# A change to a kernel

A Trainium2 kernel in raw Bass. Each change is traced through the code before it is run; then its result is given, and at the end why.

## The inputs

From the reference program:

~~~python
kernel_name = 'mk_gnn_resnorm_d4_gnn_r8_548fa7'
~~~

The reference program's inputs, by name, type and shape:

~~~text
x: float32 [6250, 128]
src: int32 [106250]
dst: int32 [106250]
edge_type_4: int32 [106250]
L0_gnn_W_proj: float32 [128, 128]
L0_gnn_a_src: float32 [1, 4, 32]
L0_gnn_a_tgt: float32 [1, 4, 32]
L0_gnn_bias: float32 [128]
L1_gnn_W_msg: float32 [128, 128]
L1_gnn_W_self: float32 [128, 128]
L1_gnn_b_self: float32 [128]
L1_gnn_gamma: float32 [128]
L1_gnn_beta: float32 [128]
L2_gnn_w_i: float32 [128]
L2_gnn_w_j: float32 [128]
L3_gnn_weight: float32 [5, 128, 128]
L3_gnn_bias: float32 [5, 128]
~~~

## The kernel

This version passes the check below. Parts that the changes do not touch are left out, as marked.

~~~python
import numpy as np
from contextlib import ExitStack
import concourse.bass as bass
from concourse import mybir
FP = mybir.dt.float32
BF = mybir.dt.bfloat16
I32 = mybir.dt.int32
ALU = mybir.AluOpType
ACT = mybir.ActivationFunctionType
AXX = mybir.AxisListType.X
RMAX = bass.bass_isa.ReduceOp.max
ds = bass.ds
P = 128
N = 6250
E = 106250
D = 128
# ... lines 17 to 20 left out
NB = -(-N // P)
NP = NB * P
LAST = N - (NB - 1) * P
U = 8
RING = 4
K = -(-E // (P * U * RING)) * U * RING
GROUPS = K // U
LAPS = K // (U * RING)
FIRST = 3
CHUNKS = LAPS - FIRST
LEFT = CHUNKS * 2
AHEAD = U * RING
TG = -(-K // P)
KP = TG * P
W = 96
GP = P // U
WIDE = NP + W
# ... lines 38 to 61 left out
class Chain:
    def __init__(self, eng, sem, start=0):
        self.eng, self.sem, self.start, self.n = eng, sem, start, 0
    def step(self, ins):
        self.n += 1
        ins.then_inc(self.sem, 1)
        self.eng.wait_ge(self.sem, self.start + self.n)
# ... lines 69 to 71 left out
        self.turned = sem(f"{name}_n_turned")
        self.taken = sem(f"{name}_n_taken")
        self.x_in, self.x_used = sem(f"{name}_n_xin"), sem(f"{name}_n_xused")
        self.chain, self.part_chain = sem(f"{name}_n_chain"), sem(f"{name}_n_pchain")
        self.root_in, self.root_out = sem(f"{name}_n_rin"), sem(f"{name}_n_rout")
        self.inverted, self.scaled = sem(f"{name}_n_inv"), sem(f"{name}_n_scaled")
        self.rows_ready, self.stored = sem(f"{name}_n_rows"), sem(f"{name}_n_stored")
        self.rows_turned, self.copied = sem(f"{name}_n_rturned"), sem(f"{name}_n_copied")
        self.multiplied, self.kept = sem(f"{name}_n_mult"), sem(f"{name}_n_kept")
        self.self_out = sem(f"{name}_n_sout")
        self.parts, self.parts_out = sem(f"{name}_n_parts"), sem(f"{name}_n_pout")
def per(ap, n):
    return ap.unsqueeze(len(ap.shape)).to_broadcast([*ap.shape, n])
def times(ap, n):
    return ap.unsqueeze(1).to_broadcast([ap.shape[0], n, *ap.shape[1:]])
def build(nc, x, xT, src, dst, etype, w_proj, a_src, a_tgt, bias0, w_msgT, w_selfT, b_self,
# ... lines 88 to 90 left out
    with ctx:
        def sb(name, shape, dt=FP):
            return ctx.enter_context(nc.sbuf_tensor(name, shape, dt))
        def sem(name):
            return nc.alloc_semaphore(name=name)
# ... lines 96 to 105 left out
        MASKD = dram("run_mask", (KP * P,), BF)
# ... lines 107 to 113 left out
        T3 = dram("table3", (R * NP, D))
        SPILL = dram("rows_ahead", (GROUPS, P, U * (D + 2)))
        IDX3D = dram("index3", (P, KP), I32)
        RUNS = dram("running_max", ((K + U) * P, D))
# ... lines 118 to 120 left out
        X = XBUF[:, 0:NP].rearrange("p (b f) -> p b f", f=D)
        BIG = sb("BIG", [P, H * WIDE])
        ACC = BIG[:, 0:WIDE]
        HS = BIG[:, WIDE:WIDE + NP].rearrange("p (b f) -> p b f", f=D)
        XB = BIG[:, 2 * WIDE:2 * WIDE + NP].rearrange("p (b f) -> p b f", f=D)
        AGG = XB
# ... lines 127 to 138 left out
        at = 2 * LW
# ... lines 140 to 150 left out
        IDX3 = BIG[:, 4 * WIDE - KP:4 * WIDE].bitcast(I32)
        LO = BIG[:, 3 * WIDE + 9 * P:3 * WIDE + 9 * P + KP]
        RELROW = sb("RELROW", [P, KP])
# ... lines 154 to 168 left out
        BASE = sb("BASE", [1, TG * GP], I32)
# ... lines 170 to 176 left out
        IOTA = sb("IOTA", [P, P])
        IDENT = sb("IDENT", [P, P])
# ... lines 179 to 182 left out
        EPS = sb("EPS", [P, 1])
# ... lines 184 to 188 left out
        HAS = sb("HAS", [P, NB])
        ENDF = sb("ENDF", [P, NB])
        ENDI = sb("ENDI", [P, NB], I32)
# ... lines 192 to 195 left out
        G = sb("G", [P, RING, U, D + H])
        IC = sb("IC", [P, RING * U], I32)
        SEL = sb("SEL", [P, 2, U, W])
# ... lines 199 to 204 left out
        GW = sb("GW", [P, 2, U, D])
# ... lines 206 to 216 left out
        PS = [ctx.enter_context(nc.psum_tensor(f"PS{i}", [P, 512], FP)) for i in range(8)]
# ... lines 218 to 225 left out
        def pass_wait(eng):
            eng.sem_inc(passed, 1)
# ... lines 228 to 247 left out
            order = sb("order", [TG, GP])
# ... lines 249 to 405 left out
        def table0():
# ... lines 407 to 423 left out
            ROWI, STARTI, NEXTI = (BIG[:, at + 16 + i * LB3:at + 16 + (i + 1) * LB3].bitcast(I32) for i in range(3))
# ... lines 425 to 549 left out
        def first_indices(rows, ready):
            a.copy(IC[:], rows[:, 0:AHEAD]).then_inc(ready, RING)
# ... lines 552 to 555 left out
        def gather_group(pool, table, width, b, gathered):
            for u in range(U):
                pool.indirect_dma_start(
                    out=G[:, b, u, 0:width], out_offset=None, in_=table,
                    in_offset=bass.IndirectOffsetOnAxis(
                        ap=IC[:, b * U + u:b * U + u + 1], axis=0)).then_inc(gathered[b], 16)
# ... lines 562 to 588 left out
        def window(eng, reg):
            return eng.snap(reg, min_val=0, max_val=NP)
        def add_window(dve, w, q, sum_chain, before, den_chain=None):
# ... lines 592 to 602 left out
        def load_turn(sp, reg, pss, turn, table, n, placed_rows, terms, row_in, win_in, slots=range(RING)):
# ... lines 604 to 672 left out
        def not_counted(eng):
            return eng.value_load(FLAG[0:1, 8:9], min_val=0, max_val=1) > 0
        def is_counted(eng):
            return eng.value_load(FLAG[0:1, 8:9], min_val=0, max_val=1) < 1
# ... lines 677 to 707 left out
        def turn_rows(pe, S, n, nb, kept=False):
# ... lines 709 to 887 left out
        def edges0():
# ... lines 889 to 983 left out
            STEPS = 7
# ... lines 985 to 1075 left out
                def _(pool):
                    gather_rows(pool, T0, D + H, ic_ready, opened, gathered, rows_used, 0)
# ... lines 1078 to 1240 left out
                def _(sp):
                    with sp.If(out_of_order(sp, 5)):
                        with sp.Fori(0, CHUNKS) as n:
                            load_x(sp, S, n, n * 2)
                        sp.wait_ge(S.x_in, 16 * CHUNKS)
                    sp.nop()
# ... lines 1247 to 1267 left out
                def _(pool):
                    with pool.If(out_of_order(pool, 5)):
                        pool.wait_ge(red_in, 1)
                        g.partition_all_reduce(SC[:, 1:2], SC[:, 0:1], P, RMAX).then_inc(red_out, 1)
                    pool.nop()
# ... lines 1273 to 1305 left out
                def _(sp):
                    whole = NB - 1 - LEFT
                    sp.dma_start(XIN[0:LAST, whole * P:(whole + 1) * P], x[(NB - 1) * P:N]).then_inc(tail, 16)
                    sp.dma_start(rows(XIN, whole),
                                 x[LEFT * P:(NB - 1) * P].rearrange("(b p) f -> p b f", p=P)).then_inc(S.x_in, 16)
                    sp.wait_ge(tail, 16)
# ... lines 1312 to 1421 left out
                def _(pool):
                    with pool.If(not_counted(pool)):
                        gather_rows(pool, T1, D, ic_ready, opened, gathered, pe_done, 2)
                    pool.nop()
# ... lines 1426 to 1543 left out
            def step(l):
                return begins.get(l), begins.get(l - 1), begins.get(l - 2)
# ... lines 1546 to 1788 left out
                def _(pe):
                    start_pe(pe, S)
                    messages(pe, S, 0, nb)
                    turn_rows(pe, S, 0, nb)
                    scores(pe, S, 0, nb)
                @block.gpsimd
                def _(pool):
                    pool.wait_ge(red_in, 1)
                    g.partition_all_reduce(SC[:, 8:10], SC[:, 0:2], P, RMAX).then_inc(red_out, 1)
# ... lines 1798 to 1849 left out
                def _(act):
                    with act.If(act.value_load(FLAG[0:1, 2:3], min_val=0, max_val=1) > 0):
                        with act.Fori(0, K) as tile:
                            act.wait_ge(read, tile + 1)
                            a.copy(IC[:, 0:1], SRC[:, ds(tile, 1)]).then_inc(ic_ready, 1)
                    act.nop()
# ... lines 1856 to 2056 left out
        def edges2v_wide():
# ... lines 2058 to 2064 left out
            STEPS = 6
# ... lines 2066 to 2093 left out
                def _(pool):
                    with pool.If(pool.value_load(FLAG[0:1, 3:4], min_val=0, max_val=1) > 0):
                        gather_rows(pool, V2, 2, ic_ready, opened, gathered, rows_used, 0)
# ... lines 2097 to 2160 left out
        def edges2v_near():
# ... lines 2162 to 2169 left out
            L, STEPS = U * P, 8
            PLACE = GF[:, 0:2 * L].rearrange("p (q u n) -> p q u n", q=2, u=U)
# ... lines 2172 to 2341 left out
        def edges2():
# ... lines 2343 to 2347 left out
            STEPS = 2
            with nc.Block() as block:
                @block.sync
                def _(sp):
                    with sp.If(is_general(sp)):
                        load_weights3(sp, w_in)
                        sp.wait_ge(w_in, 48)
                    sp.nop()
# ... lines 2356 to 2367 left out
                def _(pool):
                    with pool.If(is_general(pool)):
                        gather_rows(pool, T2, D, ic_ready, opened, gathered, pe_done, 2)
                    pool.nop()
# ... lines 2372 to 2426 left out
        def layer2():
# ... lines 2428 to 2440 left out
            L, STEPS, TURNS, PAIRS = U * P, 8, 2, GROUPS // 2
            ESTEPS = 5
            PLACE = BIG[:, WIDE:WIDE + 2 * L].rearrange("p (q u n) -> p q u n", q=2, u=U)
# ... lines 2444 to 2463 left out
            PICKED = 56
# ... lines 2465 to 2529 left out
            with nc.Block() as block:
                @block.sync
                def _(sp):
                    with sp.If(is_streamed(sp)):
# ... lines 2534 to 2539 left out
                        sp.dma_start(LOB[:, 0, :], LOD[0:L].unsqueeze(0).to_broadcast([P, L])).then_inc(lo_in[0], 16)
# ... lines 2541 to 2554 left out
                        sp.wait_ge(S.stored, 32 * CHUNKS + 32)
                    sp.nop()
                def act_sums(act, first, end, fetch0):
                    with act.Fori(first, end) as lap:
                        for h in range(2):
                            turn = lap * 2 + h
                            for b in range(RING):
# ... lines 2562 to 2570 left out
                                for u in range(U):
                                    ins = a.activation(PLACE[:, q, u, :],
                                                       PS[3 + 2 * q + u // 4][:, (u % 4) * P:(u % 4 + 1) * P],
                                                       ACT.Copy, scale=WE[:, q, u, 0:1])
                                ins.then_inc(place_copied, 1)
# ... lines 2576 to 2611 left out
                def gather_turns(pool, first, end, table, width):
                    with pool.Fori(first, end) as turn:
                        for b in range(RING):
                            pool.wait_ge(ic_ready, edge(turn, b) + 1)
                            pool.wait_ge(kept_rows[b], turn * 16 + 16)
                            pass_wait(pool)
                            for u in range(U):
                                pool.indirect_dma_start(
                                    out=GS[:, b, u, 0:width], out_offset=None, in_=table,
                                    in_offset=bass.IndirectOffsetOnAxis(
                                        ap=IC[:, b * U + u:b * U + u + 1], axis=0)).then_inc(gathered[b], 16)
                @block.gpsimd
                def _(pool):
                    with pool.If(is_streamed(pool)):
                        gather_turns(pool, 0, PICKED // RING, T2, D)
                        gather_turns(pool, PICKED // RING, LAPS, T2C, C)
                    pool.nop()
# ... lines 2629 to 2638 left out
                def pe_group(pe, turn, b):
# ... lines 2640 to 2644 left out
                    pe.wait_ge(sel_ready, i + 1)
                    pe.wait_ge(landed[b], turn * 16 + 16)
                    pe.wait_ge(added, i + 1)
# ... lines 2648 to 2710 left out
                def place_hot(dve, count, q):
                    dve.wait_ge(lo_in[q], count)
                    v.tensor_scalar(LOT[:, q, :], LOB[:, q, :], PART[:, 0:1], None, ALU.is_equal).then_inc(lo_hot, 1)
                def dve_group(dve, regs, turn, b):
                    i, q = edge(turn, b), b % 2
                    k, k8 = i * U, (i + 1) * U
                    picked = i < PICKED
# ... lines 2718 to 2734 left out
                    v.tensor_tensor(SEL[:, q], SEL[:, q], per(WEP[:, q], W), ALU.mult).then_inc(sel_ready, 1)
# ... lines 2736 to 2738 left out
                    dve.sem_inc(added, 1)
# ... lines 2740 to 2753 left out
                def _(dve):
                    regs = [dve.alloc_register(f"y_base{q}") for q in range(2)]
                    with dve.If(is_streamed(dve)):
                        ce = Chain(dve, zeroed)
                        v.memset(ACC[:], 0.0).then_inc(acc_chain, 1)
# ... lines 2759 to 2774 left out
                        dve.sem_inc(added, 1)
# ... lines 2776 to 2826 left out
        def again2():
            S = Node(sem, "a2")
            with nc.Block() as block:
                @block.sync
                def _(sp):
                    with sp.If(is_general(sp)):
# ... lines 2833 to 2835 left out
                        sp.wait_ge(S.stored, 32 * CHUNKS + 32)
                    sp.nop()
                @block.scalar
                def _(act):
                    with act.If(is_general(act)):
                        start_acts(act, S)
                        with act.Fori(0, CHUNKS) as n:
                            copy_sums(act, S, n, n * 2, 2, False)
                            root(act, S, n + 1, 2)
                            write_rows(act, S, n, n * 2, 2, X, False)
# ... lines 2846 to 2848 left out
                def _(pe):
                    with pe.If(is_general(pe)):
                        start_pe(pe, S)
                        with pe.Fori(0, CHUNKS) as n:
# ... lines 2853 to 2857 left out
                def _(dve):
                    with dve.If(is_general(dve)):
                        start_dve(dve, S)
                        dve.sem_inc(S.kept, 1)
                        with dve.Fori(0, CHUNKS) as n:
# ... lines 2863 to 2866 left out
        def rest2():
            S = Node(sem, "r2")
            idx_in = sem("r2_idx")
            nb = NB - LEFT
            with nc.Block() as block:
                @block.sync
                def _(sp):
                    sp.dma_start(IDX3, IDX3D).then_inc(idx_in, 16)
                    sp.sem_inc(S.stored, 32)
                    store_rows3(sp, S, 0, LEFT, nb)
                    sp.wait_ge(S.stored, 32 + 16 * nb)
                    sp.wait_ge(idx_in, 16)
                @block.scalar
                def _(act):
                    start_acts(act, S)
                    copy_sums(act, S, 0, LEFT, nb, False)
                    root(act, S, 1, nb)
                    write_rows(act, S, 0, LEFT, nb, X, False)
                    copy_turned(act, S, 0, nb)
                @block.tensor
                def _(pe):
                    start_pe(pe, S)
                    turn_sums(pe, S, 0, nb, False)
                    turn_rows(pe, S, 0, nb)
                    relations(pe, S, 0, nb)
                @block.vector
                def _(dve):
                    start_dve(dve, S)
                    dve.sem_inc(S.kept, 1)
                    mix_weighted(dve, S, 0, LEFT, nb)
                    scales(dve, S, 1, 0, nb)
                    keep_relations(dve, S, 0, LEFT, nb)
        def edges3():
            ic_ready, turned, scanned = sem("e3_ic"), sem("e3_turned"), sem("e3_scanned")
            back, copied, zeroed = sem("e3_back"), sem("e3_copied"), sem("e3_zeroed")
            gathered = [sem(f"e3_gathered{b}") for b in range(RING)]
            mask_in, stored = [sem("e3_mask0"), sem("e3_mask1")], [sem("e3_stored0"), sem("e3_stored1")]
            chain = sem("e3_chain")
            L = U * P
            MB = BIG[:, 3 * WIDE:3 * WIDE + L].bitcast(BF).rearrange("p (q e) -> p q e", q=2)
            RM = GW[:].rearrange("p q u f -> p q (u f)")
            RB = BIG[:, 3 * WIDE + L:3 * WIDE + 3 * L].rearrange("p (q u f) -> p q u f", q=2, u=U)
            groups_out = RUNS.rearrange("(i u p) f -> p i u f", u=U, p=P)
# ... lines 2910 to 2956 stand in the diff
                                           RM[:, q, u * P:(u + 1) * P], IDENT[:])
# ... lines 2958 to 2999 stand in the diff
            got = [sem(f"f_got{c}") for c in range(-(-NB // 4))]
            chain, root_in, root_out, scaled = sem("f_chain"), sem("f_rin"), sem("f_rout"), sem("f_scaled")
            inverted, written, stored = sem("f_inverted"), sem("f_written"), sem("f_stored")
            MO = GF[:, 0:NB * 8].rearrange("p (b f) -> p b f", f=8)
            B6 = GF[:, NB * 8:NB * 14].rearrange("p (b f) -> p b f", f=6)
            parts = [(c, c * 4, min(NB, c * 4 + 4)) for c in range(len(got))]
# ... lines 3006 to 3015 stand in the diff
                    dve.wait_ge(inverted, c + 1)
                    v.scalar_tensor_tensor(MO[:, b0:b1, 3], MO[:, b0:b1, 4], -1.0, MO[:, b0:b1, 2], ALU.mult,
# ... lines 3018 to 3073 stand in the diff
            nc.all_engine_barrier()
def kernel(x, src, dst, edge_type_4, L0_gnn_W_proj, L0_gnn_a_src, L0_gnn_a_tgt, L0_gnn_bias, L1_gnn_W_msg,
           L1_gnn_W_self, L1_gnn_b_self, L1_gnn_gamma, L1_gnn_beta, L2_gnn_w_i, L2_gnn_w_j, L3_gnn_weight,
           L3_gnn_bias):
    import concourse.bacc as bacc
    from concourse.bass_utils import run_bass_kernel_spmd
    x = np.asarray(x)
    row = lambda y: np.asarray(y).reshape(1, -1)
    arrays = {
        "x": x, "xT": x.T, "src": src, "dst": dst, "etype": edge_type_4, "w_proj": L0_gnn_W_proj,
        "a_src": row(L0_gnn_a_src), "a_tgt": row(L0_gnn_a_tgt), "bias0": row(L0_gnn_bias),
        "w_msgT": np.asarray(L1_gnn_W_msg).T, "w_selfT": np.asarray(L1_gnn_W_self).T, "b_self": row(L1_gnn_b_self),
        "gamma": row(L1_gnn_gamma), "beta": row(L1_gnn_beta), "w_i": row(L2_gnn_w_i).T, "w_j": row(L2_gnn_w_j).T,
# ... lines 3087 to 3092 left out
    args["out"] = nc.dram_tensor("out", (N, D), FP, kind="ExternalOutput").ap()
    build(nc, **args)
    return run_bass_kernel_spmd(nc, [arrays], core_ids=[0]).results[0]["out"]
~~~

## The check

Each version is built for the chip and then run in the instruction-level simulator with its race detector on. The run must end, and the outputs must be finite and agree with the reference within bounds. A version can fail by a data race, a semaphore race, a deadlock, NaN or inf, wrong values, a read of memory that it has not written, or a refusal by the build. The simulator fills memory that was never written with NaN and refuses most reads of bytes that still belong to an earlier tile.

## Change 1, to the kernel above

~~~diff
--- before.py
+++ after.py
@@ -2910,47 +2910,53 @@
             with nc.Block() as block:
                 @block.scalar
                 def _(act):
-                    first_indices(IDX3, ic_ready)
-                    act.sem_inc(copied, 2)
-                    with act.Fori(0, LAPS) as turn:
-                        for b in range(RING):
-                            i, q = turn * RING + b, 1 - b % 2
-                            k = act.snap(turn * AHEAD + (b * U + AHEAD), min_val=AHEAD, max_val=K + AHEAD - U)
-                            act.wait_ge(turned, i + 1)
-                            a.copy(IC[:, b * U:(b + 1) * U], IDX3[:, ds(k, U)]).then_inc(ic_ready, 1)
-                            act.wait_ge(back, i + 2)
-                            act.wait_ge(stored[q], (turn * 2 + b // 2) * 16 + 16)
-                            a.copy(RB[:, q, 0:4, :], PS[4 + 2 * q][:].rearrange("p (u f) -> p u f", u=4))
-                            a.copy(RB[:, q, 4:8, :], PS[5 + 2 * q][:].rearrange("p (u f) -> p u f", u=4)).then_inc(copied, 1)
-                    act.wait_ge(back, GROUPS + 2)
-                    act.wait_ge(stored[1], (LAPS * 2) * 16 + 16)
-                    a.copy(RB[:, 1, 0:4, :], PS[6][:].rearrange("p (u f) -> p u f", u=4))
-                    a.copy(RB[:, 1, 4:8, :], PS[7][:].rearrange("p (u f) -> p u f", u=4)).then_inc(copied, 1)
+                    with act.If(not_counted(act)):
+                        first_indices(IDX3, ic_ready)
+                        act.sem_inc(copied, 2)
+                        with act.Fori(0, LAPS) as turn:
+                            for b in range(RING):
+                                i, q = turn * RING + b, 1 - b % 2
+                                k = act.snap(turn * AHEAD + (b * U + AHEAD), min_val=AHEAD, max_val=K + AHEAD - U)
+                                act.wait_ge(turned, i + 1)
+                                a.copy(IC[:, b * U:(b + 1) * U], IDX3[:, ds(k, U)]).then_inc(ic_ready, 1)
+                                act.wait_ge(back, i + 2)
+                                act.wait_ge(stored[q], (turn * 2 + b // 2) * 16 + 16)
+                                a.copy(RB[:, q, 0:4, :], PS[4 + 2 * q][:].rearrange("p (u f) -> p u f", u=4))
+                                a.copy(RB[:, q, 4:8, :], PS[5 + 2 * q][:].rearrange("p (u f) -> p u f", u=4)).then_inc(copied, 1)
+                        act.wait_ge(back, GROUPS + 2)
+                        act.wait_ge(stored[1], (LAPS * 2) * 16 + 16)
+                        a.copy(RB[:, 1, 0:4, :], PS[6][:].rearrange("p (u f) -> p u f", u=4))
+                        a.copy(RB[:, 1, 4:8, :], PS[7][:].rearrange("p (u f) -> p u f", u=4)).then_inc(copied, 1)
+                    act.nop()
                 @block.gpsimd
                 def _(pool):
-                    with pool.Fori(0, LAPS) as turn:
-                        for b in range(RING):
-                            pool.wait_ge(ic_ready, turn * RING + b + 1)
-                            pass_wait(pool)
-                            gather_group(pool, T3, D, b, gathered)
+                    with pool.If(not_counted(pool)):
+                        with pool.Fori(0, LAPS) as turn:
+                            for b in range(RING):
+                                pool.wait_ge(ic_ready, turn * RING + b + 1)
+                                pass_wait(pool)
+                                gather_group(pool, T3, D, b, gathered)
+                    pool.nop()
                 @block.sync
                 def _(sp):
-                    sp.sem_inc(stored[0], 16)
-                    sp.sem_inc(stored[1], 16)
-                    sp.wait_ge(zeroed, 1)
-                    with sp.Fori(0, LAPS) as turn:
-                        for b in range(RING):
-                            i, q = turn * RING + b, 1 - b % 2
-                            sp.wait_ge(scanned, i + 1)
-                            sp.dma_start(MB[:, b % 2, :], MASKD[ds(turn * (RING * L) + b * L, L)].unsqueeze(0)
-                                         .to_broadcast([P, L])).then_inc(mask_in[b % 2], 16)
-                            sp.wait_ge(copied, i + 3)
-                            sp.dma_start(groups_out[:, ds(i, 1), :, :].rearrange("p i u f -> p (i u) f"),
-                                         RB[:, q]).then_inc(stored[q], 16)
-                    sp.wait_ge(copied, GROUPS + 3)
-                    sp.dma_start(groups_out[:, GROUPS, :, :], RB[:, 1]).then_inc(stored[1], 16)
-                    sp.wait_ge(stored[0], LAPS * 2 * 16 + 16)
-                    sp.wait_ge(stored[1], LAPS * 2 * 16 + 32)
+                    with sp.If(not_counted(sp)):
+                        sp.sem_inc(stored[0], 16)
+                        sp.sem_inc(stored[1], 16)
+                        sp.wait_ge(zeroed, 1)
+                        with sp.Fori(0, LAPS) as turn:
+                            for b in range(RING):
+                                i, q = turn * RING + b, 1 - b % 2
+                                sp.wait_ge(scanned, i + 1)
+                                sp.dma_start(MB[:, b % 2, :], MASKD[ds(turn * (RING * L) + b * L, L)].unsqueeze(0)
+                                             .to_broadcast([P, L])).then_inc(mask_in[b % 2], 16)
+                                sp.wait_ge(copied, i + 3)
+                                sp.dma_start(groups_out[:, ds(i, 1), :, :].rearrange("p i u f -> p (i u) f"),
+                                             RB[:, q]).then_inc(stored[q], 16)
+                        sp.wait_ge(copied, GROUPS + 3)
+                        sp.dma_start(groups_out[:, GROUPS, :, :], RB[:, 1]).then_inc(stored[1], 16)
+                        sp.wait_ge(stored[0], LAPS * 2 * 16 + 16)
+                        sp.wait_ge(stored[1], LAPS * 2 * 16 + 32)
+                    sp.nop()
                 def turn_back(pe, q):
                     for u in range(U):
                         last = t.transpose(PS[4 + 2 * q + u // 4][:, (u % 4) * P:(u % 4 + 1) * P],
@@ -2958,42 +2964,46 @@
                     last.then_inc(back, 1)
                 @block.tensor
                 def _(pe):
-                    pe.sem_inc(back, 1)
-                    with pe.Fori(0, LAPS) as turn:
-                        for b in range(RING):
-                            i, q = turn * RING + b, b % 2
-                            pe.wait_ge(gathered[b], turn * (16 * U) + 16 * U)
-                            pe.wait_ge(scanned, i + 1)
-                            for u in range(U):
-                                last = t.transpose(PS[2 * q + u // 4][:, (u % 4) * P:(u % 4 + 1) * P],
-                                                   G[:, b, u, 0:D], IDENT[:])
-                            last.then_inc(turned, 1)
-                            pe.wait_ge(scanned, i + 2)
-                            pe.wait_ge(copied, i + 1)
-                            turn_back(pe, 1 - q)
-                    pe.wait_ge(scanned, GROUPS + 2)
-                    pe.wait_ge(copied, GROUPS + 1)
-                    turn_back(pe, 1)
+                    with pe.If(not_counted(pe)):
+                        pe.sem_inc(back, 1)
+                        with pe.Fori(0, LAPS) as turn:
+                            for b in range(RING):
+                                i, q = turn * RING + b, b % 2
+                                pe.wait_ge(gathered[b], turn * (16 * U) + 16 * U)
+                                pe.wait_ge(scanned, i + 1)
+                                for u in range(U):
+                                    last = t.transpose(PS[2 * q + u // 4][:, (u % 4) * P:(u % 4 + 1) * P],
+                                                       G[:, b, u, 0:D], IDENT[:])
+                                last.then_inc(turned, 1)
+                                pe.wait_ge(scanned, i + 2)
+                                pe.wait_ge(copied, i + 1)
+                                turn_back(pe, 1 - q)
+                        pe.wait_ge(scanned, GROUPS + 2)
+                        pe.wait_ge(copied, GROUPS + 1)
+                        turn_back(pe, 1)
+                    pe.nop()
                 @block.vector
                 def _(dve):
-                    v.memset(GW[:], 0.0).then_inc(chain, 1)
-                    dve.wait_ge(chain, 1)
-                    dve.sem_inc(scanned, 2)
-                    dve.sem_inc(zeroed, 1)
-                    with dve.Fori(0, LAPS) as turn:
-                        for b in range(RING):
-                            i, q = turn * RING + b, b % 2
-                            dve.wait_ge(turned, i + 1)
-                            dve.wait_ge(mask_in[q], (turn * 2 + b // 2) * 16 + 16)
-                            dve.wait_ge(back, i + 1)
-                            for h in range(2):
-                                before = RM[:, 1 - q, L - 1:L] if h == 0 else RM[:, q, L // 2 - 1:L // 2]
-                                dve.wait_ge(chain, i * 2 + h + 1)
-                                v.tensor_tensor_scan(RM[:, q, h * 512:(h + 1) * 512],
-                                                     MB[:, q, h * 512:(h + 1) * 512], PS[2 * q + h][:],
-                                                     before, ALU.min, ALU.max).then_inc(chain, 1)
-                            dve.wait_ge(chain, i * 2 + 3)
-                            dve.sem_inc(scanned, 1)
+                    with dve.If(not_counted(dve)):
+                        v.memset(GW[:], 0.0).then_inc(chain, 1)
+                        dve.wait_ge(chain, 1)
+                        dve.sem_inc(scanned, 2)
+                        dve.sem_inc(zeroed, 1)
+                        with dve.Fori(0, LAPS) as turn:
+                            for b in range(RING):
+                                i, q = turn * RING + b, b % 2
+                                dve.wait_ge(turned, i + 1)
+                                dve.wait_ge(mask_in[q], (turn * 2 + b // 2) * 16 + 16)
+                                dve.wait_ge(back, i + 1)
+                                for h in range(2):
+                                    before = RM[:, 1 - q, L - 1:L] if h == 0 else RM[:, q, L // 2 - 1:L // 2]
+                                    dve.wait_ge(chain, i * 2 + h + 1)
+                                    v.tensor_tensor_scan(RM[:, q, h * 512:(h + 1) * 512],
+                                                         MB[:, q, h * 512:(h + 1) * 512], PS[2 * q + h][:],
+                                                         before, ALU.min, ALU.max).then_inc(chain, 1)
+                                dve.wait_ge(chain, i * 2 + 3)
+                                dve.sem_inc(scanned, 1)
+                    dve.nop()
         def rows(ap, nb):
             return ap[:, 0:nb * P].rearrange("p (b f) -> p b f", f=D)
         def finish():
@@ -3006,10 +3016,12 @@
             with nc.Block() as block:
                 @block.gpsimd
                 def _(pool):
-                    for blk in range(NB):
-                        pool.indirect_dma_start(out=AGG[:, blk, :], out_offset=None, in_=RUNS,
-                                                in_offset=bass.IndirectOffsetOnAxis(ap=ENDI[:, blk:blk + 1], axis=0)
-                                                ).then_inc(got[blk // 4], 16)
+                    with pool.If(not_counted(pool)):
+                        for blk in range(NB):
+                            pool.indirect_dma_start(out=AGG[:, blk, :], out_offset=None, in_=RUNS,
+                                                    in_offset=bass.IndirectOffsetOnAxis(ap=ENDI[:, blk:blk + 1], axis=0)
+                                                    ).then_inc(got[blk // 4], 16)
+                    pool.nop()
                 def scale_part(dve, c, b0, b1):
                     dve.wait_ge(root_out, c + 1)
                     v.reciprocal(MO[:, b0:b1, 2], MO[:, b0:b1, 2]).then_inc(inverted, 1)
@@ -3018,56 +3030,297 @@
                                            ALU.mult).then_inc(scaled, 1)
                 @block.vector
                 def _(dve):
-                    ch = Chain(dve, chain)
-                    for c, b0, b1 in parts:
-                        A, Y = AGG[:, b0:b1, :], X[:, b0:b1, :]
-                        dve.wait_ge(got[c], 16 * (b1 - b0))
-                        ch.step(v.tensor_tensor(A, A, per(HAS[:, b0:b1], D), ALU.mult))
-                        ch.step(v.tensor_tensor(A, A, HS[:, b0:b1, :], ALU.add))
-                        ch.step(v.tensor_tensor(Y, Y, A, ALU.add))
-                        for blk in range(b0, b1):
-                            ins = v.bn_stats(B6[:, blk, :], X[:, blk, :])
-                        ch.step(ins)
-                        for blk in range(b0, b1):
-                            ins = v.bn_aggr(MO[:, blk, 4:6], B6[:, blk, :])
-                        ins.then_inc(root_in, 1)
-                        if c:
-                            scale_part(dve, *parts[c - 1])
-                    scale_part(dve, *parts[-1])
+                    with dve.If(not_counted(dve)):
+                        ch = Chain(dve, chain)
+                        for c, b0, b1 in parts:
+                            A, Y = AGG[:, b0:b1, :], X[:, b0:b1, :]
+                            dve.wait_ge(got[c], 16 * (b1 - b0))
+                            ch.step(v.tensor_tensor(A, A, per(HAS[:, b0:b1], D), ALU.mult))
+                            ch.step(v.tensor_tensor(A, A, HS[:, b0:b1, :], ALU.add))
+                            ch.step(v.tensor_tensor(Y, Y, A, ALU.add))
+                            for blk in range(b0, b1):
+                                ins = v.bn_stats(B6[:, blk, :], X[:, blk, :])
+                            ch.step(ins)
+                            for blk in range(b0, b1):
+                                ins = v.bn_aggr(MO[:, blk, 4:6], B6[:, blk, :])
+                            ins.then_inc(root_in, 1)
+                            if c:
+                                scale_part(dve, *parts[c - 1])
+                        scale_part(dve, *parts[-1])
+                    dve.nop()
                 @block.scalar
                 def _(act):
-                    for c, b0, b1 in parts:
-                        act.wait_ge(root_in, c + 1)
-                        a.activation(MO[:, b0:b1, 2], MO[:, b0:b1, 5], ACT.Sqrt, bias=EPS[:]).then_inc(root_out, 1)
-                        if c:
-                            act.wait_ge(scaled, c)
-                            _, p0, p1 = parts[c - 1]
-                            for blk in range(p0, p1):
-                                ins = a.activation(X[:, blk, :], X[:, blk, :], ACT.Identity, bias=MO[:, blk, 3:4],
-                                                   scale=MO[:, blk, 2:3])
-                            ins.then_inc(written, 1)
-                    act.wait_ge(scaled, len(parts))
-                    _, p0, p1 = parts[-1]
-                    for blk in range(p0, p1):
+                    with act.If(not_counted(act)):
+                        for c, b0, b1 in parts:
+                            act.wait_ge(root_in, c + 1)
+                            a.activation(MO[:, b0:b1, 2], MO[:, b0:b1, 5], ACT.Sqrt, bias=EPS[:]).then_inc(root_out, 1)
+                            if c:
+                                act.wait_ge(scaled, c)
+                                _, p0, p1 = parts[c - 1]
+                                for blk in range(p0, p1):
+                                    ins = a.activation(X[:, blk, :], X[:, blk, :], ACT.Identity, bias=MO[:, blk, 3:4],
+                                                       scale=MO[:, blk, 2:3])
+                                ins.then_inc(written, 1)
+                        act.wait_ge(scaled, len(parts))
+                        _, p0, p1 = parts[-1]
+                        for blk in range(p0, p1):
+                            ins = a.activation(X[:, blk, :], X[:, blk, :], ACT.Identity, bias=MO[:, blk, 3:4],
+                                               scale=MO[:, blk, 2:3])
+                        ins.then_inc(written, 1)
+                    act.nop()
+                @block.sync
+                def _(sp):
+                    with sp.If(not_counted(sp)):
+                        for c, b0, b1 in parts:
+                            sp.wait_ge(written, c + 1)
+                            if b1 < NB:
+                                sp.dma_start(out[b0 * P:b1 * P].rearrange("(b p) f -> p b f", p=P),
+                                             X[:, b0:b1, :]).then_inc(stored, 16)
+                            else:
+                                if b1 - 1 > b0:
+                                    sp.dma_start(out[b0 * P:(NB - 1) * P].rearrange("(b p) f -> p b f", p=P),
+                                                 X[:, b0:NB - 1, :]).then_inc(stored, 16)
+                                    sp.wait_ge(stored, 16 * c + 16)
+                                sp.dma_start(out[(NB - 1) * P:N], X[0:LAST, NB - 1, :]).then_inc(stored, 16)
+                        sp.wait_ge(stored, 16 * len(parts) + (16 if (NB - 1) % 4 else 0))
+                    sp.nop()
+        def edges3_ends():
+            ic_ready, turned, scanned, back = sem("e4_ic"), sem("e4_turned"), sem("e4_scanned"), sem("e4_back")
+            copied, sel_ready, picked, added = sem("e4_copied"), sem("e4_sel"), sem("e4_picked"), sem("e4_added")
+            gathered = [sem(f"e4_gathered{b}") for b in range(RING)]
+            mask_in, ends_in = [sem("e4_mask0"), sem("e4_mask1")], sem("e4_endsin")
+            zeroed, chain, end_chain, ends_ready = sem("e4_zeroed"), sem("e4_chain"), sem("e4_echain"), sem("e4_ends")
+            ends_turned = sem("e4_eturned")
+            sums_turned, taken, node_chain = sem("e4_sums"), sem("e4_taken"), sem("e4_nchain")
+            root_in, root_out, inverted = sem("e4_rin"), sem("e4_rout"), sem("e4_inv")
+            scaled, written, stored = sem("e4_scaled"), sem("e4_written"), sem("e4_stored")
+            L = U * P
+            MB = BIG[:, 3 * WIDE:3 * WIDE + L].bitcast(BF).rearrange("p (q e) -> p q e", q=2)
+            RM = GW[:].rearrange("p q u f -> p q (u f)")
+            RB = BIG[:, 3 * WIDE + L:3 * WIDE + 3 * L].rearrange("p (q u f) -> p q u f", q=2, u=U)
+            at = 2 * WIDE
+            NEXT = BIG[:, at:at + KP // 2].bitcast(BF).rearrange("p (g e) -> p g e", e=P)
+            at += KP // 2
+            ENDROW = BIG[:, at:at + KP]
+            at += KP
+            ENDREL = BIG[:, at:at + KP]
+            at += KP
+            MO = BIG[:, at:at + NB * 8].rearrange("p (b f) -> p b f", f=8)
+            at += NB * 8
+            B6 = BIG[:, at:at + NB * 6].rearrange("p (b f) -> p b f", f=6)
+            FULL, REST = K // P, K % P
+            events = [(2 * n, 2) for n in range(CHUNKS)] + [(LEFT, NB - LEFT)]
+            def event(i, later):
+                n = (i - later) // RING - FIRST
+                return n if (i - later) % RING == 0 and 0 <= n < CHUNKS else None
+            with nc.Block() as block:
+                def load_mask(sp, i):
+                    if i >= 2:
+                        sp.wait_ge(scanned, i - 1)
+                    sp.dma_start(MB[:, i % 2, :], MASKD[i * L:(i + 1) * L].unsqueeze(0)
+                                 .to_broadcast([P, L])).then_inc(mask_in[i % 2], 16)
+                def store_out(sp, n):
+                    b0, nb = events[n]
+                    sp.wait_ge(written, n + 1)
+                    if b0 + nb < NB:
+                        sp.dma_start(out[b0 * P:(b0 + nb) * P].rearrange("(b p) f -> p b f", p=P),
+                                     X[:, b0:b0 + nb, :]).then_inc(stored, 16)
+                    else:
+                        sp.dma_start(out[b0 * P:(NB - 1) * P].rearrange("(b p) f -> p b f", p=P),
+                                     X[:, b0:NB - 1, :]).then_inc(stored, 16)
+                        sp.dma_start(out[(NB - 1) * P:N], X[0:LAST, NB - 1, :]).then_inc(stored, 16)
+                @block.sync
+                def _(sp):
+                    with sp.If(is_counted(sp)):
+                        sp.dma_start(NEXT[:, 0:FULL, :], MASKD[1:1 + FULL * P * P]
+                                     .rearrange("(g p e) -> p g e", p=P, e=P)).then_inc(ends_in, 16)
+                        sp.dma_start(NEXT[0:REST, FULL, :], MASKD[1 + FULL * P * P:1 + K * P]
+                                     .rearrange("(p e) -> p e", e=P)).then_inc(ends_in, 16)
+                        for i in range(GROUPS):
+                            load_mask(sp, i)
+                            n = event(i, 3)
+                            if n is not None:
+                                store_out(sp, n)
+                        store_out(sp, CHUNKS - 1)
+                        store_out(sp, CHUNKS)
+                        sp.wait_ge(stored, 16 * len(events) + 16)
+                    sp.nop()
+                @block.gpsimd
+                def _(pool):
+                    with pool.If(is_counted(pool)):
+                        with pool.Fori(0, LAPS) as turn:
+                            for b in range(RING):
+                                pool.wait_ge(ic_ready, turn * RING + b + 1)
+                                pass_wait(pool)
+                                gather_group(pool, T3, D, b, gathered)
+                    pool.nop()
+                def spread(act, n):
+                    b0, nb = events[n]
+                    act.wait_ge(root_in, n + 1)
+                    a.activation(MO[:, b0:b0 + nb, 2], MO[:, b0:b0 + nb, 5], ACT.Sqrt, bias=EPS[:]).then_inc(root_out, 1)
+                def write_out(act, n):
+                    b0, nb = events[n]
+                    act.wait_ge(scaled, n + 1)
+                    for blk in range(b0, b0 + nb):
                         ins = a.activation(X[:, blk, :], X[:, blk, :], ACT.Identity, bias=MO[:, blk, 3:4],
                                            scale=MO[:, blk, 2:3])
                     ins.then_inc(written, 1)
-                @block.sync
-                def _(sp):
-                    for c, b0, b1 in parts:
-                        sp.wait_ge(written, c + 1)
-                        if b1 < NB:
-                            sp.dma_start(out[b0 * P:b1 * P].rearrange("(b p) f -> p b f", p=P),
-                                         X[:, b0:b1, :]).then_inc(stored, 16)
-                        else:
-                            if b1 - 1 > b0:
-                                sp.dma_start(out[b0 * P:(NB - 1) * P].rearrange("(b p) f -> p b f", p=P),
-                                             X[:, b0:NB - 1, :]).then_inc(stored, 16)
-                                sp.wait_ge(stored, 16 * c + 16)
-                            sp.dma_start(out[(NB - 1) * P:N], X[0:LAST, NB - 1, :]).then_inc(stored, 16)
-                    sp.wait_ge(stored, 16 * len(parts) + (16 if (NB - 1) % 4 else 0))
+                def copy_back(act, i):
+                    q = i % 2
+                    act.wait_ge(back, i + 1)
+                    if i >= 2:
+                        act.wait_ge(picked, i - 1)
+                    a.copy(RB[:, q, 0:4, :], PS[4][:].rearrange("p (u f) -> p u f", u=4))
+                    a.copy(RB[:, q, 4:8, :], PS[5][:].rearrange("p (u f) -> p u f", u=4)).then_inc(copied, 1)
+                @block.scalar
+                def _(act):
+                    with act.If(is_counted(act)):
+                        first_indices(IDX3, ic_ready)
+                        for i in range(GROUPS + 1):
+                            if i < GROUPS:
+                                b = i % RING
+                                act.wait_ge(turned, i + 1)
+                                a.copy(IC[:, b * U:(b + 1) * U],
+                                       IDX3[:, (i + RING) * U:(i + RING + 1) * U]).then_inc(ic_ready, 1)
+                            if i >= 1:
+                                copy_back(act, i - 1)
+                            if event(i, 1) is not None:
+                                spread(act, event(i, 1))
+                            if event(i, 2) is not None:
+                                write_out(act, event(i, 2))
+                        spread(act, CHUNKS)
+                        write_out(act, CHUNKS)
+                    act.nop()
+                def turn_in(pe, i):
+                    b, q = i % RING, i % 2
+                    pe.wait_ge(gathered[b], i // RING * (16 * U) + 16 * U)
+                    if i >= 2:
+                        pe.wait_ge(scanned, i - 1)
+                    for u in range(U):
+                        last = t.transpose(PS[2 * q + u // 4][:, (u % 4) * P:(u % 4 + 1) * P], G[:, b, u, 0:D], IDENT[:])
+                    last.then_inc(turned, 1)
+                def turn_back(pe, i):
+                    q = i % 2
+                    pe.wait_ge(scanned, i + 1)
+                    if i >= 1:
+                        pe.wait_ge(copied, i)
+                    for u in range(U):
+                        last = t.transpose(PS[4 + u // 4][:, (u % 4) * P:(u % 4 + 1) * P],
+                                           RM[:, q, u * P:(u + 1) * P], IDENT[:])
+                    last.then_inc(back, 1)
+                def pick(pe, i):
+                    q = i % 2
+                    pe.wait_ge(copied, i + 1)
+                    pe.wait_ge(sel_ready, i + 1)
+                    if i >= 1:
+                        pe.wait_ge(added, i)
+                    for u in range(U):
+                        last = t.matmul(PS[6][:, 0:W], RB[:, q, u, :], SEL[:, q, u, :], start=u == 0, stop=u == U - 1)
+                    last.then_inc(picked, 1)
+                def turn_nodes(pe, n, windows):
+                    b0, nb = events[n]
+                    pe.wait_ge(added, windows)
+                    if n >= 1:
+                        pe.wait_ge(taken, n)
+                    for j in range(nb):
+                        last = t.transpose(PS[7][:, j * P:(j + 1) * P], ACC[:, (b0 + j) * P:(b0 + j + 1) * P], IDENT[:])
+                    last.then_inc(sums_turned, 1)
+                @block.tensor
+                def _(pe):
+                    with pe.If(is_counted(pe)):
+                        pe.wait_ge(ends_ready, 1)
+                        for g0, g1, bank in ((0, 4, 6), (4, TG, 7)):
+                            for grp in range(g0, g1):
+                                last = t.transpose(PS[bank][:, (grp - g0) * P:(grp - g0 + 1) * P],
+                                                   ENDROW[:, grp * P:(grp + 1) * P], IDENT[:])
+                        last.then_inc(ends_turned, 1)
+                        for i in range(GROUPS + 1):
+                            if i < GROUPS:
+                                turn_in(pe, i)
+                            if i >= 1:
+                                turn_back(pe, i - 1)
+                            if i < GROUPS and event(i, 0) is not None:
+                                turn_nodes(pe, event(i, 0), i - 1)
+                            if i >= 1:
+                                pick(pe, i - 1)
+                        turn_nodes(pe, CHUNKS, GROUPS)
+                    pe.nop()
+                def select_ends(dve, i):
+                    if i >= 2:
+                        dve.wait_ge(picked, i - 1)
+                    v.tensor_tensor(SEL[:, i % 2], times(IOTA[:, 0:W], U), per(ENDREL[:, i * U:(i + 1) * U], W),
+                                    ALU.is_equal).then_inc(sel_ready, 1)
+                def scan(dve, i):
+                    q = i % 2
+                    dve.wait_ge(turned, i + 1)
+                    dve.wait_ge(mask_in[q], i // 2 * 16 + 16)
+                    if i >= 2:
+                        dve.wait_ge(back, i - 1)
+                    for h in range(2):
+                        before = RM[:, 1 - q, L - 1:L] if h == 0 else RM[:, q, L // 2 - 1:L // 2]
+                        dve.wait_ge(chain, i * 2 + h + 1)
+                        v.tensor_tensor_scan(RM[:, q, h * 512:(h + 1) * 512], MB[:, q, h * 512:(h + 1) * 512],
+                                             PS[2 * q + h][:], before, ALU.min, ALU.max).then_inc(chain, 1)
+                    dve.wait_ge(chain, i * 2 + 3)
+                    dve.sem_inc(scanned, 1)
+                def add_ends(dve, reg, i):
+                    dve.wait_ge(picked, i + 1)
+                    if i >= 1:
+                        dve.wait_ge(added, i)
+                    w = window(dve, reg)
+                    v.tensor_tensor(ACC[:, ds(w, W)], ACC[:, ds(w, W)], PS[6][:, 0:W], ALU.add).then_inc(added, 1)
+                def mix_best(dve, cn, n):
+                    b0, nb = events[n]
+                    Y = X[:, b0:b0 + nb, :]
+                    dve.wait_ge(sums_turned, n + 1)
+                    cn.step(v.tensor_tensor(Y, rows(PS[7], nb), Y, ALU.add))
+                    dve.sem_inc(taken, 1)
+                    cn.step(v.tensor_tensor(Y, Y, HS[:, b0:b0 + nb, :], ALU.add))
+                    for blk in range(b0, b0 + nb):
+                        ins = v.bn_stats(B6[:, blk, :], X[:, blk, :])
+                    cn.step(ins)
+                    for blk in range(b0, b0 + nb):
+                        ins = v.bn_aggr(MO[:, blk, 4:6], B6[:, blk, :])
+                    ins.then_inc(root_in, 1)
+                def scale(dve, n):
+                    b0, nb = events[n]
+                    dve.wait_ge(root_out, n + 1)
+                    v.reciprocal(MO[:, b0:b0 + nb, 2], MO[:, b0:b0 + nb, 2]).then_inc(inverted, 1)
+                    dve.wait_ge(inverted, n + 1)
+                    v.scalar_tensor_tensor(MO[:, b0:b0 + nb, 3], MO[:, b0:b0 + nb, 4], -1.0, MO[:, b0:b0 + nb, 2],
+                                           ALU.mult, ALU.mult).then_inc(scaled, 1)
+                @block.vector
+                def _(dve):
+                    regs = [dve.alloc_register(f"e4_base{q}") for q in range(2)]
+                    with dve.If(is_counted(dve)):
+                        ce, cn = Chain(dve, end_chain), Chain(dve, node_chain)
+                        v.memset(NEXT[REST:P, FULL, :], 1.0)
+                        v.memset(GW[:], 0.0).then_inc(chain, 1)
+                        ce.step(v.tensor_scalar(ENDROW, RELROW[:], 1.0, None, ALU.add))
+                        dve.wait_ge(ends_in, 32)
+                        ce.step(v.scalar_tensor_tensor(ENDROW, NEXT.rearrange("p g e -> p (g e)"), 0.0, ENDROW,
+                                                       ALU.is_lt, ALU.mult))
+                        dve.sem_inc(ends_ready, 1)
+                        dve.wait_ge(ends_turned, 1)
+                        v.tensor_scalar(ENDREL[:, 0:4 * P], PS[6][:], -1.0, None, ALU.add)
+                        ce.step(v.tensor_scalar(ENDREL[:, 4 * P:KP], PS[7][:, 0:KP - 4 * P], -1.0, None, ALU.add))
+                        ce.step(v.memset(ACC[:], 0.0))
+                        for i in range(GROUPS + 1):
+                            if event(i, 2) is not None:
+                                scale(dve, event(i, 2))
+                            if i < GROUPS:
+                                dve.reg_load([regs[i % 2]], BASE[0:1, i:i + 1])
+                                select_ends(dve, i)
+                                scan(dve, i)
+                            if i >= 1:
+                                add_ends(dve, regs[(i - 1) % 2], i - 1)
+                            if i < GROUPS and event(i, 0) is not None:
+                                mix_best(dve, cn, event(i, 0))
+                        mix_best(dve, cn, CHUNKS)
+                        scale(dve, CHUNKS)
+                    dve.nop()
         for stage in (edge_lists, table0, exact0, edges0, again0, rest0, edges1, edges1_counted, again1, rest1, exact2, edges2v_wide,
-                      edges2v_near, scale_rows, edges2, layer2, again2, rest2, edges3, exact3, finish):
+                      edges2v_near, scale_rows, edges2, layer2, again2, rest2, edges3, exact3, finish, edges3_ends):
             before = nc.snapshot_sems()
             stage()
             nc.clear_and_free_semaphores(nc.allocated_since(before))
~~~

### Trace

1. Hunks in order.
 - Hunk 1 (edges3: act, pool, sp) puts the old bodies under `If(not_counted(...))`, with a trailing `nop()`. IDX3, IC, RB, MB, G, RUNS and their semaphores are otherwise unaltered.
 - Hunk 2 (edges3: pe, dve) does the same for PS[0..7] and RM.
 - Hunks 3 and 4 (finish) gate pool, vector, scalar and sync the same way. They also add `edges3_ends`, which has new semaphores e4_*, new views NEXT, ENDROW, ENDREL, MO, B6 in BIG, reuses ACC, MB, RM, RB, SEL, G, IC, X, HS, PS[0..7], and stores to `out`.
 - The stage list gains `edges3_ends` at its end.

2. Constants. NB = 49, NP = 6272, LAST = 106. 106250 / 4096 rounds up to 26, so K = 832, GROUPS = 104, LAPS = 26, CHUNKS = 23, LEFT = 46. TG = 7, KP = 896, FULL = 6, REST = 64, L = 1024. `events` has 24 entries: (0,2) … (44,2), then (46,3).

3. The gates. Does every engine of edges3 and finish take the same side? All five engines in edges3 and all four in finish read FLAG[0:1, 8:9] through `not_counted`, and edges3_ends reads the same word through `is_counted`. Nothing printed writes FLAG between them; exact3 is left out. So exactly one of the two paths stores `out`. Which value the inputs give is not printed.

4. Layout from 2*WIDE. NEXT takes 448 columns, ENDROW 896, ENDREL 896, MO 392, B6 294: 2926 of 6368 columns. MB and RB take 3072 columns from 3*WIDE, and IDX3 begins at 4*WIDE-896, which is 5472 columns past 3*WIDE. No overlap; HS at WIDE and ACC at 0 are separate.

5. NEXT and the ends. Element (p, g, e) is MASKD[(g*128+p)*128 + e + 1], the mask of the next edge. The last index read is K*P = 106496, inside KP*P = 114688; the lines that write MASKD are left out. `v.memset(NEXT[REST:P, FULL, :], 1.0)` covers partitions 64 to 127 of group 6, disjoint from the DMA's 0 to 63. ENDROW is (NEXT < 0) * (rel + 1), transposed by PE into PS[6] and PS[7] (4 and 3 blocks of 128), minus 1 into ENDREL. PE waits `ends_ready`, DVE waits `ends_turned`. The first pick needs `sel_ready`, which DVE raises after both reads of PS[6] and PS[7]. Ordered.

6. Groups, first trips. PE trip 0: turn_in(0) waits gathered[0] >= 128, raises turned to 1. DVE trip 0: select_ends(0), then scan(0) waits turned >= 1, mask 16 and chain >= 1 (the GW memset), raising scanned to 1. PE trip 1: turn_in(1), then turn_back(0) waits scanned >= 1. ACT trip 1 waits turned >= 2 and back >= 1, raising copied to 1. PE then does pick(0) with copied 1, sel_ready 1. DVE trip 1 does scan(1), then add_ends(0) waits picked >= 1. Trip 2: select_ends(2) waits picked >= 1; pick(1) waits added >= 1, done in DVE trip 1. No cycle.

7. Slot reuse at a middle trip, i = 50. scan(50) writes RM slot 0 after back >= 49, the turn_back of group 48. turn_in(50) rewrites PS[0], PS[1] after scanned >= 49. copy_back(50) rewrites RB slot 0 after picked >= 49. turn_back(50) rewrites PS[4], PS[5] after copied >= 50. pick(50) rewrites PS[6] after added >= 50. load_mask(50) waits scanned >= 49. Each count names the last reader of its slot on another engine, and `chain` orders the scans among themselves, so banks and buffers hold. IC for group i+4 is copied after turned >= i+1, and the last copy reads IDX3 columns 856 to 863, below 896.

8. Node events. `event(i, 0)` gives n = 0 at i = 12 and n = 22 at i = 100. turn_nodes at i = 12 waits added >= 11 and reads ACC blocks 0 and 1. Can add_ends(11) write ACC during that read? It waits picked >= 12, and pick(11) follows turn_nodes on PE, where matmuls complete in program order. Closed by `dve.wait_ge(picked, i + 1)`. mix_best waits sums_turned >= n+1; PS[7] is reused after `taken`. ACT spread is at trip 13, DVE scale and ACT write_out at trip 14, and these wait root_in, root_out and scaled in turn without a cycle.

9. Registers. DVE loads regs[i % 2] at trip i and uses regs[(i-1) % 2] for group i-1; at trip 104 it uses regs[1], loaded at trip 103. Right value each time.

10. Stores on SP. The loop is `for i in range(GROUPS)` with `n = event(i, 3)`. First: i = 15 gives (12)//4 - 3 = 0. Middle: i = 59 gives 56//4 - 3 = 11. Last: i = 103 gives 100 % 4 = 0 and 100//4 - 3 = 22, and 0 <= 22 < 23, so event returns 22. The range runs to 103, so `store_out(sp, 22)` is issued inside the loop. Right after the loop stands `store_out(sp, CHUNKS - 1)`, which is store_out(sp, 22) again. Is the second copy held back? Its only wait is `sp.wait_ge(written, n + 1)`, written >= 23, already met by the first copy. Nothing waits on `stored` between.

11. Consequence. Two DMAs write out[5632:5888] (blocks 44 and 45) from the same X, back to back, with no completion wait. The Trainium skill's DMA page says that two DMAs through one engine or queue are not ordered in their writes; only the completion semaphore orders them. So two writes of the same DRAM bytes are unordered. The bytes are equal, so values would stay right, but the overlap is a write-write race.

12. The count at the end. Increments of `stored`: 23 * 16 in the loop, 16 for the duplicate, 32 for the last event: 416. The wait is `16 * len(events) + 16` = 400. So 400 can be met while one DMA's increments are outstanding, by any mixture, and the semaphore is then cleared by `clear_and_free_semaphores`. This is a semaphore race, met later than step 11. It also lets the final tail store be unconfirmed at the end.

13. Weighing. The compute pipeline closes everywhere printed. The duplicate store of chunk 22 is certain whenever the counted path runs, and that path is the evident purpose of the new stage. The first fault met is the unordered pair of DRAM writes; the short wait of 400 against 416 comes after it. Forecast: the race detector should report a data race on `out`, with the semaphore fault as the second possibility. A pass remains only if the flag sends this input the old way or the detector ignores both.

Verdict before the run: it fails with a data race (chance of passing: 12 in 100).

### Result

The version failed with a data race.

~~~text
RaceCondition: Single-core race (core 0)
WRITE(out) without proper synchronization with prior op WRITE(out) that updates e4_stored to 368, but this WRITE only waited on e4_stored >= 352 since its last clear or decrement (3406 increments before that are not counted). Both are SDMA packets (numbered per (queue, engine) ring, over the whole run, in the order their producers registered them): prior is packets on HWDGE queue of SP (qSPDynamicHW) engines 0,1,2,3,4,5,6,7,8,9,10,11,12,13,14,15 (#1226 on engine 0); current is packets on HWDGE queue of SP (qSPDynamicHW) engines 0,1,2,3,4,5,6,7,8,9,10,11,12,13,14,15 (#1227 on engine 0): same ri [cut]
Prior Instruction I-30503 :  SP DMACopy wait:S[e4_written]>=23 out=[dt.float32@out_set+720896:[[128, 128], [16384, 2], [1, 128]]] in=[dt.float32@XBUF_set+5632:[[6368, 128], [128, 2], [1, 128]]] queue=qSPDynamicHW mode=Copy oob_is_err=True cce_op=AluOpType.bypass single_packet=False ant_dge_precooked=True  update:S[e4_stored]+=16
Current Instruction I-30505 :  SP DMACopy wait:S[e4_written]>=23 out=[dt.float32@out_set+720896:[[128, 128], [16384, 2], [1, 128]]] in=[dt.float32@XBUF_set+5632:[[6368, 128], [128, 2], [1, 128]]] queue=qSPDynamicHW mode=Copy oob_is_err=True cce_op=AluOpType.bypass single_packet=False ant_dge_precooked=True  update:S[e4_stored]+=16
~~~

## Why change 1 failed

Another version passed the same check. Against the failing version:

~~~diff
--- before.py
+++ after.py
@@ -3126,6 +3126,7 @@
                         sp.dma_start(out[b0 * P:(b0 + nb) * P].rearrange("(b p) f -> p b f", p=P),
                                      X[:, b0:b0 + nb, :]).then_inc(stored, 16)
                     else:
+                        sp.wait_ge(stored, 16 * n)
                         sp.dma_start(out[b0 * P:(NB - 1) * P].rearrange("(b p) f -> p b f", p=P),
                                      X[:, b0:NB - 1, :]).then_inc(stored, 16)
                         sp.dma_start(out[(NB - 1) * P:N], X[0:LAST, NB - 1, :]).then_inc(stored, 16)
@@ -3141,7 +3142,6 @@
                             n = event(i, 3)
                             if n is not None:
                                 store_out(sp, n)
-                        store_out(sp, CHUNKS - 1)
                         store_out(sp, CHUNKS)
                         sp.wait_ge(stored, 16 * len(events) + 16)
                     sp.nop()
~~~

The last trip of SP's `for i in range(GROUPS)` is i = 103. There `event(i, 3)` gives 100 // 4 - 3 = 22, so `store_out(sp, n)` already stores chunk 22. The next line, `store_out(sp, CHUNKS - 1)`, stores it again.

Both DMAs wait only on `sp.wait_ge(written, n + 1)`, which is 23. Each writes from offset 720896 = 5632 * 128 of `out`. I-30503 brings `e4_stored` to 23 * 16 = 368, and I-30505 does not wait for that. The message credits it with 352; no printed SP line before it waits on `stored`, so the source of that figure stays open.

The rule comes from the message and from the Trainium skill's DMA page: the writes of two DMAs on one queue are not ordered without a wait on a completion semaphore.

Deleting `store_out(sp, CHUNKS - 1)` cures the race, since one write of those rows remains. The added `sp.wait_ge(stored, 16 * n)` stands before the last event's stores and plays no part in this pair.

On a chip this pair alone should do no harm: both copies read the same X bytes, which no printed line rewrites between them (not run).

The trace in hindsight. Step 10 decided it: the loop bound was followed to i = 103 and n = 22, and the second `store_out(sp, CHUNKS - 1)` was set against it. Step 11 named the rule and the equal bytes. The result settles the doubt of steps 3 and 13: the counted path ran on this input, although the lines that write FLAG are left out. Step 12's second fault recounts to 368 + 16 + 32 = 416 against a wait of 400; the run stopped before it, so it is not run. The passing version has 368 + 32 = 400, equal to its wait, and lacks that fault.

To carry over. When a software-pipelined loop is followed by hand-written drain calls, compute which event the last trip already issued, and check that the semaphore total equals the final wait.
